# A change to a kernel

A Trainium2 kernel in raw Bass. Each change is traced through the code before it is run; then its result is given, and at the end why.

## The inputs

From the reference program:

~~~python
kernel_name = 'mk_decoder_postln_d1_seqx_r4_13d3c4'
~~~

The reference program's inputs, by name, type and shape:

~~~text
x: float32 [4, 1024, 256]
ctx_1024: float32 [4, 154, 256]
L0_attn_A_log: float32 [64]
L0_attn_B: float32 [64, 256]
L0_attn_C: float32 [256, 64]
L0_attn_D: float32 [256]
L0_attn_delta: float32 [256]
L0_attn_gamma: float32 [256]
L0_attn_beta: float32 [256]
L0_attn_freq_align: float32 [256]
L0_attn_reward: float32 [256]
L0_xattn_Wq: float32 [256, 256]
L0_xattn_Wkv: float32 [256, 512]
L0_xattn_Wout: float32 [256, 256]
L0_xattn_bout: float32 [256]
L0_ffn_w1_w: float32 [1024, 256]
L0_ffn_w1_s: float32 [1024]
L0_ffn_w2_w: float32 [1024, 256]
L0_ffn_w2_s: float32 [1024]
L0_ffn_h1_w: float32 [1024, 1024]
L0_ffn_h1_s: float32 [1024]
L0_ffn_h2_w: float32 [1024, 1024]
L0_ffn_h2_s: float32 [1024]
L0_ffn_w3_w: float32 [256, 1024]
L0_ffn_w3_s: float32 [256]
~~~

## The kernel

This version passes the check below. Parts that the changes do not touch are left out, as marked.

~~~python
import numpy as np
from contextlib import ExitStack
import concourse.bass as bass
from concourse import mybir
ALU = mybir.AluOpType
ACT = mybir.ActivationFunctionType
AX_X = mybir.AxisListType.X
F32 = mybir.dt.float32
F32R = mybir.dt.float32r
BF16 = mybir.dt.bfloat16
P = 128
B, L, D = 4, 1024, 256
NT = B * L // P
CH = L // P
NS = 64
M = 154
H, DH = 16, 16
HG = 4
NG = H // HG
IT = B * NG
KEYS = L + M
KP = 1184
KT = 10
F = 1024
# ... lines 25 to 29 left out
def tensors(nc, stack):
    def sb(name, shape, dtype=F32):
        return stack.enter_context(nc.sbuf_tensor(name, shape, dtype))
    def sem(name):
        return stack.enter_context(nc.semaphore(name))
    return sb, sem
def phase_convolution(nc, m, a):
    GR = 16
    NGR = D // GR
    RING = 4
    with ExitStack() as st:
        sb, sem = tensors(nc, st)
        U = sb("x_reversed", [P, NT, D])
        Y = sb("conv_out", [P, NT, D])
        TZ = sb("toeplitz", [P, RING, GR, P])
# ... lines 45 to 85 left out
        y_mm = sem("carry_matmul_done")
# ... lines 87 to 273 left out
        sb, sem = tensors(nc, st)
# ... lines 275 to 306 left out
def phase_projections(nc, m, a):
    SLOTS = 4
    with ExitStack() as st:
        sb, sem = tensors(nc, st)
# ... lines 311 to 319 left out
        ld = sem("weights_loaded")
        wsp = sem("weights_split")
        ones = sem("ones_ready")
# ... lines 323 to 334 left out
        done = [0] * SLOTS
        before = []
        for n, (kind, mt, c0, cols) in enumerate(plan):
# ... lines 338 to 341 left out
        def _(sp):
# ... lines 343 to 345 left out
            for n, (kind, mt, c0, cols) in enumerate(plan):
                s = n % SLOTS
                sp.wait_ge(p3, n + 1)
                for hg in range(2):
                    rows = parts[64 * hg:64 * hg + 64, s, :, :]
# ... lines 351 to 362 left out
        def _(gp):
# ... lines 364 to 374 left out
        def _(act):
# ... lines 376 to 397 left out
        def _(v):
# ... lines 399 to 412 left out
        def _(pe):
            pe.wait_ge(wsp, 4)
            for n, (kind, mt, c0, cols) in enumerate(plan):
# ... lines 416 to 418 left out
                xh, xl = (ch, cl) if kind == "c" else (m.x1h, m.x1l)
                for i, (kt, wt, xt) in enumerate((kt, wt, xt) for kt in range(2)
                                                 for wt, xt in ((wh, xl), (wl, xh), (wh, xh))):
                    mm = nc.tensor.matmul(m.ps[:, n % 4, 0:cols], wt[:, kt, w0:w0 + P], xt[:, kt, c0:c0 + cols],
                                          start=(i == 0), stop=(i == 5))
                mm.then_inc(qk_mm, 1)
            for n, (b, t, rows) in enumerate(v_plan):
                if n >= 4:
                    pe.wait_ge(v_cp, n - 3)
                if t < CH:
                    xh, xl, c0 = m.x1h, m.x1l, L * b + P * t
                else:
                    xh, xl, c0 = ch, cl, M * b + P * (t - CH)
                for i, (kt, wt, xt) in enumerate((kt, wt, xt) for kt in range(2)
                                                 for wt, xt in ((wh, xl), (wl, xh), (wh, xh))):
                    mm = nc.tensor.matmul(m.ps[0:rows, 4 + n % 4, 0:D], xt[:, kt, c0:c0 + rows],
                                          wt[:, kt, 2 * D:3 * D], start=(i == 0), stop=(i == 5))
                mm.then_inc(v_mm, 1)
# ... lines 437 to 439 left out
        for kt in range(4 * (c + 1)):
# ... lines 441 to 443 left out
def max_plan():
    units = []
    for h in range(HG):
        for i in range(CH):
# ... lines 448 to 454 left out
            units += [(h, i, c, pc) for c, pc in enumerate(chunks)]
    return units
TERMS = ((0, 0), (0, 1), (1, 0), (0, 2), (2, 0), (1, 1))
TR = 16 * len(TERMS)
# ... lines 459 to 470 stand in the diff
        mxp = sb("max_partial", [P, HG * CH, 3])
        negm = sb("minus_max", [P, HG * CH])
        rst = sb("minus_max_rest", [P, HG * CH])
        M3 = sb("minus_max_parts", [P, 3, HG * CH], BF16)
        MT = sb("minus_max_rows", [3 * HG * CH, P], BF16)
        ini = sem("constants_ready")
        ld = [sem(f"step_loaded_{s}") for s in range(S)]
        mr = [sem(f"max_rows_loaded_{s}") for s in range(S)]
# ... lines 479 to 481 left out
        t_mm = sem("small_transpose_done")
        mt_rd = sem("max_rows_ready")
        mw = sem("max_rows_written")
        s_mm = sem("score_pair_done")
        e_dn = sem("exp_pair_done")
        k_dn = sem("pair_masked")
        p_dn = sem("pv_step_done")
        o_cp = sem("pv_bank_read")
        r_dn = sem("inverse_ready")
        o_rd = sem("out_ready")
        turn = sem("waits_carried")
        o_wr = [sem(f"out_written_{c}") for c in range(2)]
        steps = score_plan()
# ... lines 495 to 511 stand in the diff
                for t, (pq, pk) in enumerate(TERMS):
                    sp.dma_start(Q[s][DH * t:DH * t + DH, :, :],
                                 m.q_dram[n, :, pq, :].rearrange("(h r) l -> r h l", r=DH)).then_inc(ld[s], 16)
                    sp.dma_start(K[s][DH * t:DH * t + DH, :, 0:KEYS],
                                 m.k_dram[n, :, pk, 0:KEYS].rearrange("(h r) l -> r h l", r=DH)).then_inc(ld[s], 16)
                sp.dma_start(V[s][:, 0:KT - 1, :],
                             m.v_dram[n, 0:P * (KT - 1), :].rearrange("(t p) c -> p t c", p=P)).then_inc(ld[s], 16)
                sp.dma_start(V[s][0:M - P, KT - 1, :],
                             m.v_dram[n, P * (KT - 1):P * (KT - 1) + M - P, :]).then_inc(ld[s], 16)
            def max_rows(n, s):
                sp.wait_ge(mt_rd, n + 1)
                sp.dma_start(m.max_dram[:, :], MT[:, :]).then_inc(mw, 16)
# ... lines 524 to 562 stand in the diff
        @blk.scalar
# ... lines 564 to 586 stand in the diff
                v.memset(K[s][TR:MR, :, :], 1.0).then_inc(ini, 1)
            v.sem_inc(o_rd, 1)
            v.wait_ge(ini, 1 + S)
            def unit(n, u):
                h, i, c, pieces = units[u]
                v.wait_ge(nat, n * NU + u + 1)
                width = pieces[-1][0] + pieces[-1][2]
                j = CH * h + i
                v.tensor_reduce(mxp[:, j, c:c + 1], m.ps[:, u % 2, 0:width], AX_X, ALU.max).then_inc(red, 1)
            def maximum(n):
                v.wait_ge(red, (n + 1) * NU)
                v.tensor_reduce(negm[:, :], mxp[:, :, :], AX_X, ALU.max, negate=True).then_inc(mx, 1)
                v.wait_ge(mx, n * 5 + 1)
                v.tensor_copy(M3[:, 0, :], negm[:, :]).then_inc(mx, 1)
                v.wait_ge(mx, n * 5 + 2)
                v.tensor_tensor(rst[:, :], negm[:, :], M3[:, 0, :], ALU.subtract).then_inc(mx, 1)
                v.wait_ge(mx, n * 5 + 3)
                v.tensor_copy(M3[:, 1, :], rst[:, :]).then_inc(mx, 1)
                v.wait_ge(mx, n * 5 + 4)
                v.tensor_tensor(M3[:, 2, :], rst[:, :], M3[:, 1, :], ALU.subtract).then_inc(mx, 1)
            def max_rows(n, s, use, first=False):
                v.wait_ge(t_mm, 1 if first else n * 3)
                if not first:
# ... lines 610 to 616 stand in the diff
                v.reciprocal(rc[:, :, :], q[:, :, :, DH]).then_inc(r_dn, 1)
                v.wait_ge(r_dn, 2 * n + c + 1)
                v.wait_ge(o_wr[c], n * 16 + 16)
                v.tensor_tensor(O[:, c, :, :, :], q[:, :, :, 0:DH],
                                rc[:, :, :].unsqueeze(3).to_broadcast([P, 4, HG, DH]), ALU.mult).then_inc(o_rd, 1)
            for u in range(NU):
# ... lines 623 to 645 stand in the diff
                    pe.wait_ge(red, n * NU + u - 1)
                bank = u % 2
                for col, k0, kn, masked in pieces:
                    mm = nc.tensor.matmul(m.ps[:, bank, col:col + kn], Q[s][0:TR, h, P * i:P * i + P],
                                          K[s][0:TR, h, k0:k0 + kn], start=True, stop=not masked)
                    if masked:
                        mm = nc.tensor.matmul(m.ps[:, bank, col + kn - P:col + kn], m.ident_bf[:, :],
                                              m.mask_bf[:, :], start=False, stop=True)
                mm.then_inc(nat, 1)
            def max_rows(n, first=False):
                pe.wait_ge(mx, n * 5 + 5)
                if not first:
# ... lines 658 to 689 stand in the diff
                if si in diag:
                    pe.wait_ge(k_dn, n * 2 * len(diag) + 2 * diag.index(si) + 2)
                first = kt == 0
                last = kt == KT - 1
                if first:
                    pe.wait_ge(o_cp, 2 * n + c + 1)
                if rows < P:
# ... lines 697 to 703 stand in the diff
            pe.wait_ge(ld[0], LOADS)
# ... lines 705 to 728 stand in the diff
        sb, sem = tensors(nc, st)
        w = sb("wout", [P, 2, D])
        wh = sb("wout_high", [P, 2, D], F32R)
        wl = sb("wout_low", [P, 2, D], F32R)
# ... lines 733 to 740 left out
        ld = sem("wout_loaded")
# ... lines 742 to 758 left out
        blk = st.enter_context(nc.Block())
        @blk.sync
        def _(sp):
            sp.dma_start(w[:, :, :], a["Wout"].rearrange("(k p) n -> p k n", p=P)).then_inc(ld, 16)
            def store(g):
                sp.wait_ge(x2r, 4 * g + 4)
                sp.dma_start(m.x2_dram[512 * g:512 * g + 512, :].rearrange("(t p) d -> p t d", p=P),
                             m.x1[:, 4 * g:4 * g + 4, :]).then_inc(x_wr, 16)
                sp.wait_ge(x_cp, 2 * g + 2)
                sp.dma_start(m.x2t_dram[:, 512 * g:512 * g + 512].rearrange("(k p) t -> p k t", p=P),
                             xt[:, g % 2, :, :]).then_inc(t_wr[g % 2], 16)
# ... lines 770 to 783 left out
        def _(gp):
# ... lines 785 to 788 left out
        def _(act):
# ... lines 790 to 808 left out
        def _(v):
# ... lines 810 to 837 left out
        def _(pe):
            def in_transposes(g):
                pe.wait_ge(o_ld[g % 2], 64 * (g // 2 + 1))
                for kt in range(2):
                    if g >= 1:
                        pe.wait_ge(ol_r, 2 * g - 1 + kt)
                    for q in range(4):
                        mm = nc.tensor.transpose(
                            m.ps[:, kt, P * q:P * q + P],
                            o[:, g % 2, q, 2 * kt:2 * kt + 2, :].rearrange("p g d -> p (g d)"), m.ident[:, :])
                    mm.then_inc(tr, 1)
            def out_transposes(g):
                for kt in range(2):
# ... lines 851 to 853 left out
                    for q in range(4):
                        mm = nc.tensor.transpose(m.ps[:, 6 + kt, P * q:P * q + P],
                                                 m.x1[:, 4 * g + q, P * kt:P * kt + P], m.ident[:, :])
                    mm.then_inc(x_tr, 1)
            pe.wait_ge(wsp, 2)
            in_transposes(0)
            for g in range(NB):
                if g + 1 < NB:
                    in_transposes(g + 1)
                pe.wait_ge(ol_r, 2 * g + 2)
                for j in range(2):
                    if g >= 2:
                        pe.wait_ge(z_r, 2 * g - 3 + j)
                    for q in range(2 * j, 2 * j + 2):
                        for i, (kt, x, y) in enumerate((kt, x, y) for kt in range(2)
                                                       for x, y in ((ol, wh), (oh, wl), (oh, wh))):
                            mm = nc.tensor.matmul(m.ps[:, 2 + 2 * (g % 2) + j, D * (q % 2):D * (q % 2) + D],
                                                  x[:, g % 2, kt, P * q:P * q + P], y[:, kt, :],
                                                  start=(i == 0), stop=(i == 5))
                    mm.then_inc(pj, 1)
                if g >= 1:
                    out_transposes(g - 1)
            out_transposes(NB - 1)
def weight_stream(nc, m, st, tag, jobs, done):
    RING = 2
# ... lines 879 to 900 stand in the diff
        sb, sem = tensors(nc, st)
        w1 = [sb(f"w1_{p}", [P, 2, F], F32R) for p in ("high", "low")]
        w2 = [sb(f"w2_{p}", [P, 2, F], F32R) for p in ("high", "low")]
        h1 = [sb(f"h1_{p}", [P, 8, F], F32R) for p in ("high", "low")]
        s1 = sb("w1_scale", [P, 8])
# ... lines 906 to 908 left out
        xh = sb("x2_high", [P, 2, 512], F32R)
        xl = sb("x2_low", [P, 2, 512], F32R)
        g = sb("silu_out", [P, 2, 512])
        h = sb("gated", [P, 2, 512])
        hh = sb("gated_high", [P, 2, 8, 512], F32R)
        hl = sb("gated_low", [P, 2, 8, 512], F32R)
        y = sb("gelu_out", [P, 4, 512])
        sc = sem("scales_loaded")
        w_dn = sem("weight_rows_split")
# ... lines 918 to 921 left out
        g_r = sem("silu_ready")
        h_r = sem("gated_ready")
        hh_r = sem("gated_high_ready")
        hl_r = sem("gated_low_ready")
        y_mm = sem("hidden_tile_done")
        y_r = sem("gelu_ready")
        y_wr = [sem(f"gelu_written_{i}") for i in range(4)]
        jobs = []
# ... lines 930 to 936 stand in the diff
            up(0, 0)
            with eng.Fori(0, NB // 2 - 1) as i:
                for p in range(2):
                    up(i * 2 + (p + 1), (p + 1) % 2)
                    down(i * 2 + p, p)
            up(NB - 1, 1)
            down(NB - 2, 0)
            down(NB - 1, 1)
        @blk.sync
        def _(sp):
            for t, n in ((s1, "w1_s"), (s2, "w2_s"), (s3, "h1_s")):
                sp.dma_start(t[:, :], a[n]).then_inc(sc, 16)
            sp.dma_start(x[:, :, :], m.x2t_dram[:, 0:512].rearrange("(k p) t -> p k t", p=P)).then_inc(x_ld, 16)
            w_sync(sp)
            x2t = m.x2t_dram.rearrange("(k p) (b t) -> b p k t", p=P, t=512)
            with sp.Fori(1, NB) as t:
                sp.wait_ge(x_lo, t)
                sp.dma_start(x[:, :, :], x2t[t, :, :, :]).then_inc(x_ld, 16)
        @blk.gpsimd
        def _(gp):
            gp.sem_inc(hl_r, 2)
            w_pool(gp)
            def up(t, p):
                for mt in range(8):
                    gp.wait_ge(hh_r, t * 8 + (mt + 1))
                    gp.tensor_tensor(hl[:, p, mt, :], h[:, mt % 2, :], hh[:, p, mt, :].bitcast(F32),
                                     ALU.subtract).then_inc(hl_r, 1)
            block_loop(gp, up, lambda t, p: None)
        @blk.scalar
        def _(act):
            act.sem_inc(y_r, 4)
            for s in range(4):
                act.sem_inc(y_wr[s], 16)
            act.wait_ge(sc, 48)
            def up(t, p):
                act.wait_ge(x_ld, t * 16 + 16)
                act.wait_ge(u_mm, t * 8)
                act.activation(xh[:, :, :], x[:, :, :], ACT.Copy).then_inc(x_hi, 1)
                def high(mt):
                    act.wait_ge(h_r, t * 8 + (mt + 3))
                    act.activation(hh[:, p, mt, :], h[:, mt % 2, :], ACT.Copy).then_inc(hh_r, 1)
                for mt in range(8):
                    act.wait_ge(u_mm, t * 8 + (mt + 1))
                    act.wait_ge(h_r, t * 8 + (mt + 1))
                    act.activation(g[:, mt % 2, :], m.ps[:, 2 * (mt % 2), :], ACT.Silu,
                                   scale=s1[:, mt:mt + 1]).then_inc(g_r, 1)
                    if mt:
                        high(mt - 1)
                high(7)
            def down(t, p):
                for mt in range(8):
                    s = mt % 4
                    act.wait_ge(y_mm, t * 8 + (mt + 1))
                    act.wait_ge(y_wr[s], t * 32 + 16 * (mt // 4 + 1))
                    act.activation(y[:, s, :], m.ps[:, 4 + s, :], ACT.Gelu, scale=s3[:, mt:mt + 1]).then_inc(y_r, 1)
                    act.wait_ge(y_r, t * 8 + (mt + 5))
                    act.dma_start(hd[t, mt, :, :], y[:, s, :]).then_inc(y_wr[s], 16)
            block_loop(act, up, down)
            for s in range(4):
                act.wait_ge(y_wr[s], NB * 32 + 16)
        @blk.vector
        def _(v):
            v.sem_inc(h_r, 2)
            w_vec(v)
            v.wait_ge(sc, 48)
            def up(t, p):
                v.wait_ge(x_hi, t + 1)
                v.tensor_tensor(xl[:, :, :], x[:, :, :], xh[:, :, :].bitcast(F32), ALU.subtract).then_inc(x_lo, 1)
                for mt in range(8):
                    v.wait_ge(g_r, t * 8 + (mt + 1))
                    v.wait_ge(hl_r, t * 8 + (mt + 1))
                    v.scalar_tensor_tensor(h[:, mt % 2, :], m.ps[:, 2 * (mt % 2) + 1, :], s2[:, mt:mt + 1],
                                           g[:, mt % 2, :], ALU.mult, ALU.mult).then_inc(h_r, 1)
# ... lines 1010 to 1036 stand in the diff
        sb, sem = tensors(nc, st)
        h2 = [sb(f"h2_{p}", [P, 8, F], F32R) for p in ("high", "low")]
        w3 = [sb(f"w3_{p}", [P, 8, D], F32R) for p in ("high", "low")]
        s4 = sb("h2_scale", [P, 8])
        s5 = sb("w3_scale", [P, D])
        hs = sb("hidden_rows", [P, 4, 512])
        hh = sb("hidden_high", [P, 2, 8, 512], F32R)
        hl = sb("hidden_low", [P, 2, 8, 512], F32R)
        g = sb("gelu2_out", [P, 2, 512])
        gh = sb("gelu2_high", [P, 8, 512], F32R)
        gl = sb("gelu2_low", [P, 8, 512], F32R)
# ... lines 1048 to 1054 left out
        w_dn = sem("weight_rows_split_e")
        r_ld = [sem(f"hidden_row_loaded_{i}") for i in range(4)]
        hh_r = sem("hidden_high_ready")
        hl_r = sem("hidden_low_ready")
        y_mm = sem("hidden2_tile_done")
        g_r = sem("gelu2_ready")
        gh_r = sem("gelu2_high_ready")
        gl_r = sem("gelu2_low_ready")
        o_mm = sem("w3_block_done")
        x_ld = sem("x2_tiles_loaded")
        z_m = sem("scaled_ready")
# ... lines 1066 to 1070 left out
        o_r = sem("out_tiles_ready")
        turn = sem("waits_carried_e")
        o_wr = sem("out_written")
        jobs = []
# ... lines 1075 to 1081 stand in the diff
        blk = st.enter_context(nc.Block())
        def block_loop(eng, body):
            with eng.Fori(0, NB // 2 - 1) as i:
                for p in range(2):
                    body(i * 2 + p, p, True)
            body(NB - 2, 0, True)
            body(NB - 1, 1, False)
        @blk.sync
        def _(sp):
            sp.sem_inc(o_wr, 16)
            sp.dma_start(s4[:, :], a["h2_s"]).then_inc(sc, 16)
            sp.dma_start(s5[:, :], a["w3_s"].partition_broadcast(P)).then_inc(sc, 16)
            def rows(t):
                for k in range(8):
                    sp.wait_ge(hl_r, t * 8 + (k + 1))
                    sp.dma_start(hs[:, k % 4, :], hd[t, k, :, :]).then_inc(r_ld[k % 4], 16)
            rows(0)
            w_sync(sp)
            def body(t, p, more):
                sp.wait_ge(z_a, t + 1)
                sp.dma_start(x2[:, :, :], x2d[t, :, :, :]).then_inc(x_ld, 16)
                if more:
                    rows(t + 1)
                sp.wait_ge(o_r, t * 4 + 4)
                sp.dma_start(od[t, :, :, :], z[:, :, :]).then_inc(o_wr, 16)
            block_loop(sp, body)
            sp.wait_ge(o_wr, 16 * NB + 16)
        @blk.gpsimd
        def _(gp):
            gp.sem_inc(gl_r, 2)
            gp.sem_inc(z_a, 1)
            w_pool(gp)
            def body(t, p, more):
                for mt in range(8):
                    gp.wait_ge(gh_r, t * 8 + (mt + 1))
                    gp.tensor_tensor(gl[:, mt, :], g[:, mt % 2, :], gh[:, mt, :].bitcast(F32),
                                     ALU.subtract).then_inc(gl_r, 1)
                gp.wait_ge(x_ld, t * 16 + 16)
                gp.wait_ge(z_m, t * 4 + 8)
                gp.tensor_tensor(z[:, :, :], z[:, :, :], x2[:, :, :], ALU.add).then_inc(z_a, 1)
            block_loop(gp, body)
        @blk.scalar
        def _(act):
            act.sem_inc(g_r, 4)
            def high(t, p, k):
                act.wait_ge(r_ld[k % 4], t * 32 + 16 * (k // 4 + 1))
                act.activation(hh[:, p, k, :], hs[:, k % 4, :], ACT.Copy).then_inc(hh_r, 1)
            for k in range(8):
                high(0, 0, k)
            act.wait_ge(sc, 32)
            def body(t, p, more):
                for mt in range(8):
                    act.wait_ge(y_mm, t * 8 + (mt + 1))
                    act.wait_ge(gl_r, t * 8 + (mt + 1))
                    act.activation(g[:, mt % 2, :], m.ps[:, mt % 4, :], ACT.Gelu, scale=s4[:, mt:mt + 1]).then_inc(g_r, 1)
                    if more:
                        high(t + 1, 1 - p, mt)
                act.wait_ge(ba, t * 4 + 4)
                act.activation(sd[:, :], mv[:, :, 1], ACT.Sqrt, bias=m.eps[:, 0:1]).then_inc(sq, 1)
            block_loop(act, body)
        @blk.vector
        def _(v):
            v.sem_inc(hl_r, 4)
            v.sem_inc(z_m, 4)
            def low(t, p, k):
                v.wait_ge(hh_r, t * 8 + (k + 1))
                v.tensor_tensor(hl[:, p, k, :], hs[:, k % 4, :], hh[:, p, k, :].bitcast(F32),
                                ALU.subtract).then_inc(hl_r, 1)
            for k in range(8):
                low(0, 0, k)
            w_vec(v)
            v.wait_ge(sc, 32)
            def body(t, p, more):
                for mt in range(8):
                    v.wait_ge(g_r, t * 8 + (mt + 5))
                    v.tensor_copy(gh[:, mt, :], g[:, mt % 2, :]).then_inc(gh_r, 1)
                    if more:
                        low(t + 1, 1 - p, mt)
                v.wait_ge(o_mm, t + 1)
                v.wait_ge(o_wr, t * 16 + 16)
                for q in range(4):
                    v.tensor_tensor(z[:, q, :], m.ps[:, 4 + q, 0:D], s5[:, :], ALU.mult).then_inc(z_m, 1)
# ... lines 1164 to 1167 left out
                v.sem_inc(turn, 1)
# ... lines 1169 to 1172 left out
                v.wait_ge(rr, t + 1)
                for q in range(4):
                    v.tensor_scalar(z[:, q, :], z[:, q, :], mv[:, q, 0:1], rs[:, q:q + 1], ALU.subtract,
                                    ALU.mult).then_inc(o_r, 1)
# ... lines 1177 to 1201 stand in the diff
        def sb(name, shape, dtype=F32):
            return st.enter_context(nc.sbuf_tensor(name, shape, dtype))
        m.ps = st.enter_context(nc.psum_tensor("psum", [P, 8, 512], F32))
        m.ident = sb("ident", [P, P])
# ... lines 1206 to 1209 left out
        m.q_dram = nc.dram_tensor("q_scratch", [IT, HG * DH, 3, L], BF16).ap()
        m.k_dram = nc.dram_tensor("k_scratch", [IT, HG * DH, 3, KP], BF16).ap()
        m.v_dram = nc.dram_tensor("v_scratch", [IT, KT * P, HG * 32], F32).ap()
        m.o_dram = nc.dram_tensor("o_scratch", [IT, 2, P, 4, HG * DH], F32).ap()
# ... lines 1214 to 1217 left out
        with ExitStack() as st1:
# ... lines 1219 to 1221 left out
            with ExitStack() as st2:
                m.x1h = st2.enter_context(nc.sbuf_tensor("x1t_high", [P, 2, B * L], F32R))
                m.x1l = st2.enter_context(nc.sbuf_tensor("x1t_low", [P, 2, B * L], F32R))
# ... lines 1225 to 1268 left out
~~~

## The check

Each version is built for the chip and then run in the instruction-level simulator with its race detector on. The run must end, and the outputs must be finite and agree with the reference within bounds. A version can fail by a data race, a semaphore race, a deadlock, NaN or inf, wrong values, a read of memory that it has not written, or a refusal by the build. The simulator fills memory that was never written with NaN and refuses most reads of bytes that still belong to an earlier tile. The race detector takes semaphore waits and drains, with what follows from them, as order. Queue order serves between TensorE's matmuls and transposes, except in the row-tile case below; on another engine it does not order a compute instruction's write after an earlier compute instruction's read, whatever the distance. It also counts as data races, when nothing orders them, two engines on one PSUM bank and 32-partition quadrant, reads included; two matmuls from different row tiles of one tiling mode into one bank and quadrant; and two Pool instructions in which different Q7 cores both read or both write the same 16 partitions, the cores being counted from each operand's start partition. A wait on an engine's compute instruction covers its earlier compute instructions. Most reads of SBUF or PSUM bytes last written under another tensor's name are refused, padding included.

## Change 1, to the kernel above

~~~diff
--- before.py
+++ after.py
@@ -459,12 +459,16 @@
 MR = TR + 3
 def phase_attention(nc, m, a):
     S = 3
+    RP = 8
+    AHEAD = 2
+    ROT = 6
+    UPS = 4
     with ExitStack() as st:
         sb, sem = tensors(nc, st)
         Q = [sb(f"q_rows_{s}", [MR, HG, L], BF16) for s in range(S)]
         K = [sb(f"k_rows_{s}", [MR, HG, KP], BF16) for s in range(S)]
         V = [sb(f"v_rows_{s}", [P, KT, HG * 32]) for s in range(S)]
-        PR = sb("probabilities", [P, 4, 2, 512])
+        PR = sb("probabilities", [P, RP, 2, 512])
         OT = sb("out_transposed", [P, 2, 512])
         O = sb("out_heads", [P, 2, 4, HG, DH])
         rc = sb("denominator_inverse", [P, 4, HG])
@@ -495,17 +499,21 @@
         units = max_plan()
         NU, NSP = len(units), len(steps)
         NSC = 2 * NSP
-        MAXED = 14
+        assert NU == UPS * NSP
+        MAXED = NSP - ROT
         LOADS = 16 * 14
         diag = [si for si, (c, kt, rows, off) in enumerate(steps) if kt < CH and kt >= 4 * c]
-        def unit_range(si):
-            return range(NU * si // MAXED, NU * (si + 1) // MAXED) if si < MAXED else range(0)
+        def units_at(si, more, more2):
+            ahead, u = (1, UPS * (si + ROT)) if si < MAXED else (2, UPS * (si - MAXED))
+            return [(ahead, u + k) for k in range(UPS)] if (more if ahead == 1 else more2) else []
         blk = st.enter_context(nc.Block())
         def loop(eng, body):
-            with eng.Fori(0, (IT - 1) // S) as i:
-                for s in range(S):
-                    body(i * S + s, s, i, True)
-            body(IT - 1, (IT - 1) % S, (IT - 1) // S, False)
+            body(0, 0, 0, True, True, True)
+            with eng.Fori(0, (IT - 4) // S) as i:
+                for j in range(S):
+                    body(i * S + (j + 1), (j + 1) % S, i + (j + 1) // S, False, True, True)
+            for n in range(IT - 3, IT):
+                body(n, n % S, n // S, False, n < IT - 1, n < IT - 2)
         @blk.sync
         def _(sp):
             def load(n, s):
@@ -524,39 +532,39 @@
                 sp.wait_ge(mw, n * 16 + 16)
                 sp.dma_start(Q[s][TR:MR, :, :].rearrange("o h l -> o (h l)"),
                              m.max_dram.rearrange("(o k) p -> o (k p)", o=3)).then_inc(mr[s], 16)
-            def step(n, s, i, more, load_more):
-                if load_more:
-                    sp.wait_ge(p_dn, n * NSP + 2)
+            def store(n, c):
+                sp.wait_ge(o_rd, 2 * n + (c + 2))
+                sp.dma_start(m.o_dram[n, c, :, :, :],
+                             O[:, c, :, :, :].rearrange("p q h d -> p q (h d)")).then_inc(o_wr[c], 16)
+            def body(n, s, use, first, more, more2):
+                if more2:
+                    sp.wait_ge(p_dn, n * NSP + 4)
                     load(n + 2, (s + 2) % S)
-                for c in range(2):
-                    sp.wait_ge(o_rd, 2 * n + c + 2)
-                    sp.dma_start(m.o_dram[n, c, :, :, :],
-                                 O[:, c, :, :, :].rearrange("p q h d -> p q (h d)")).then_inc(o_wr[c], 16)
-                    if c == 0 and more:
-                        max_rows(n + 1, (s + 1) % S)
+                if not first:
+                    store(n - 1, 1)
+                store(n, 0)
+                if more:
+                    max_rows(n + 1, (s + 1) % S)
             for c in range(2):
                 sp.sem_inc(o_wr[c], 16)
             load(0, 0)
             load(1, 1)
             max_rows(0, 0)
-            with sp.Fori(0, 4) as i:
-                for s in range(S):
-                    step(i * S + s, s, i, True, True)
-            for n in range(12, IT):
-                step(n, n % S, n // S, n < IT - 1, n < IT - 2)
+            loop(sp, body)
+            store(IT - 1, 1)
             for c in range(2):
                 sp.wait_ge(o_wr[c], 16 * IT + 16)
         @blk.gpsimd
         def _(gp):
             gp.memset(mxp[:, :, :], LOWEST).then_inc(ini, 1)
-            def body(n, s, i, more):
+            def body(n, s, use, first, more, more2):
                 for d, si in enumerate(diag):
                     c, kt, rows, off = steps[si]
                     for pr in range(2):
                         u = 2 * si + pr
                         gp.wait_ge(e_dn, n * NSC + u + 3)
                         gp.sem_inc(turn, 1)
-                        blk_ = PR[:, u % 4, :, off:off + P]
+                        blk_ = PR[:, u % RP, :, off:off + P]
                         gp.affine_select(out=blk_, in_=blk_, compare_op=ALU.is_ge, fill=0.0, base=0,
                                          pattern=[[0, 2], [1, P]], channel_multiplier=-1).then_inc(k_dn, 1)
             loop(gp, body)
@@ -564,23 +572,25 @@
         def _(act):
             act.sem_inc(e_dn, 2)
             act.sem_inc(o_cp, 1)
-            def body(n, s, i, more):
-                def out_copy(c):
-                    act.wait_ge(p_dn, n * NSP + (6 if c == 0 else NSP) + 2)
-                    act.wait_ge(t_mm, 3 * n + 1 + c)
-                    act.activation(OT[:, c, :], m.ps[:, 6, :], ACT.Copy).then_inc(o_cp, 1)
+            def out_copy(n, c):
+                act.wait_ge(p_dn, n * NSP + ((6 if c == 0 else NSP) + 4))
+                act.wait_ge(t_mm, n * 3 + (c + 1))
+                act.activation(OT[:, c, :], m.ps[:, 6, :], ACT.Copy).then_inc(o_cp, 1)
+            def body(n, s, use, first, more, more2):
                 for si, (c, kt, rows, off) in enumerate(steps):
                     for pr in range(2):
                         u = 2 * si + pr
-                        act.wait_ge(s_mm, n * NSC + u + 1)
-                        act.wait_ge(p_dn, n * NSP + si + 1)
+                        act.wait_ge(s_mm, n * NSC + (u + 1))
+                        act.wait_ge(p_dn, n * NSP + (si + 1))
                         b0 = 2 + 2 * (u % 2)
-                        act.activation(PR[0:rows, u % 4, :, off:512], m.ps[0:rows, b0:b0 + 2, off:512],
+                        act.activation(PR[0:rows, u % RP, :, off:512], m.ps[0:rows, b0:b0 + 2, off:512],
                                        ACT.Exp).then_inc(e_dn, 1)
-                    if si == 6:
-                        out_copy(0)
-                out_copy(1)
+                        if pr == 0 and si == 5 + AHEAD:
+                            out_copy(n, 0)
+                        if pr == 0 and si == AHEAD - 1 and not first:
+                            out_copy(n - 1, 1)
             loop(act, body)
+            out_copy(IT - 1, 1)
         @blk.vector
         def _(v):
             for s in range(S):
@@ -610,7 +620,7 @@
                     ps_, pu = (s - 1) % S, use if s else use - 1
                     v.wait_ge(mr[ps_], (pu + 1) * 16)
                 v.tensor_copy(MT[:, :], m.ps[0:3 * HG * CH, 7, 0:P // 2].bitcast(BF16)).then_inc(mt_rd, 1)
-            def normalise(n, c, more):
+            def normalise(n, c, more=True):
                 v.wait_ge(t_mm, n * 3 + (2 if c == 0 else 4 if more else 3))
                 q = m.ps[:, 7, :].rearrange("p (q h e) -> p q h e", q=4, h=HG)
                 v.wait_ge(o_rd, 2 * n + c + 1)
@@ -623,23 +633,25 @@
                 unit(0, u)
             maximum(0)
             max_rows(0, 0, 0, first=True)
-            def body(n, s, i, more):
+            for u in range(UPS * ROT):
+                unit(1, u)
+            def body(n, s, use, first, more, more2):
                 for si in range(NSP):
-                    if more:
-                        for u in unit_range(si):
-                            unit(n + 1, u)
-                        if si == MAXED - 1:
-                            maximum(n + 1)
-                        if si == MAXED:
-                            s1 = (s + 1) % S
-                            max_rows(n + 1, s1, i + (1 if s == S - 1 else 0))
+                    for ahead, u in units_at(si, more, more2):
+                        unit(n + ahead, u)
+                    if si == 2 and not first:
+                        normalise(n - 1, 1)
                     if si == 8:
-                        normalise(n, 0, more)
-                normalise(n, 1, more)
+                        normalise(n, 0)
+                    if si == MAXED - 1 and more:
+                        maximum(n + 1)
+                    if si == MAXED and more:
+                        max_rows(n + 1, (s + 1) % S, use + (s + 1) // S)
             loop(v, body)
+            normalise(IT - 1, 1, more=False)
         @blk.tensor
         def _(pe):
-            pe.sem_inc(p_dn, 2)
+            pe.sem_inc(p_dn, 4)
             def unit(n, u, s, first=False):
                 h, i, c, pieces = units[u]
                 if not first or u >= 2:
@@ -658,32 +670,31 @@
                     pe.wait_ge(o_rd, 2 * n)
                 nc.tensor.transpose(m.ps[0:3 * HG * CH, 7, 0:P // 2].bitcast(BF16),
                                     M3[:, :, :].rearrange("p a b -> p (a b)"), m.ident_bf[:, :]).then_inc(t_mm, 1)
-            def out_rows(n, c, more):
-                pe.wait_ge(o_cp, 2 * n + c + 2)
+            def out_rows(n, c, last=False):
+                pe.wait_ge(o_cp, 2 * n + (c + 2))
                 if c == 0:
                     pe.wait_ge(mt_rd, n + 1)
                     pe.wait_ge(o_rd, 2 * n + 1)
-                elif more:
+                elif last:
+                    pe.wait_ge(o_rd, 2 * n + 2)
+                else:
                     pe.wait_ge(mt_rd, n + 2)
-                else:
-                    pe.wait_ge(o_rd, 2 * n + 2)
                 for q in range(4):
                     mm = nc.tensor.transpose(m.ps[:, 7, P * q:P * q + P], OT[:, c, P * q:P * q + P], m.ident[:, :])
                 mm.then_inc(t_mm, 1)
-            def scores(n, si, s, use):
+            def scores(n, si, s, use, pr):
                 c, kt, rows, off = steps[si]
-                if si == 0:
-                    pe.wait_ge(mr[s], (use + 1) * 16)
-                for pr in range(2):
-                    u = 2 * si + pr
-                    pe.wait_ge(e_dn, n * NSC + u + 1)
-                    b0 = 2 + 2 * (u % 2)
-                    for j in range(2):
-                        mm = nc.tensor.matmul(m.ps[0:rows, b0 + j, off:512],
-                                              K[s][:, 2 * pr + j, P * kt:P * kt + rows],
-                                              Q[s][:, 2 * pr + j, 512 * c + off:512 * c + 512],
-                                              start=True, stop=True)
-                    mm.then_inc(s_mm, 1)
+                if si == 0 and pr == 0:
+                    pe.wait_ge(mr[s], use * 16 + 16)
+                u = 2 * si + pr
+                pe.wait_ge(e_dn, n * NSC + (u + 1))
+                b0 = 2 + 2 * (u % 2)
+                for j in range(2):
+                    mm = nc.tensor.matmul(m.ps[0:rows, b0 + j, off:512],
+                                          K[s][:, 2 * pr + j, P * kt:P * kt + rows],
+                                          Q[s][:, 2 * pr + j, 512 * c + off:512 * c + 512],
+                                          start=True, stop=True)
+                mm.then_inc(s_mm, 1)
             def pv(n, si, s):
                 c, kt, rows, off = steps[si]
                 pe.wait_ge(e_dn, n * NSC + 2 * si + 4)
@@ -697,7 +708,7 @@
                     pe.sem_inc(turn, 1)
                 for h in range(HG):
                     mm = nc.tensor.matmul(m.ps[32 * h:32 * h + 32, 6, off:512], V[s][0:rows, kt, 32 * h:32 * h + 32],
-                                          PR[0:rows, (2 * si + h // 2) % 4, h % 2, off:512],
+                                          PR[0:rows, (2 * si + h // 2) % RP, h % 2, off:512],
                                           start=first, stop=last, tile_position=(0, 32 * h))
                 mm.then_inc(p_dn, 1)
             pe.wait_ge(ini, 1 + S)
@@ -705,24 +716,37 @@
             for u in range(NU):
                 unit(0, u, 0, first=True)
             max_rows(0, first=True)
-            def body(n, s, i, more):
-                s1 = (s + 1) % S
-                if more:
-                    pe.wait_ge(ld[s1], (i + 1 + (1 if s == S - 1 else 0)) * LOADS)
+            pe.wait_ge(ld[1], LOADS)
+            for u in range(UPS * ROT):
+                unit(1, u, 1)
+            for si in range(AHEAD):
+                for pr in range(2):
+                    scores(0, si, 0, 0, pr)
+            def body(n, s, use, first, more, more2):
+                def scores_ahead(si, pr):
+                    if si + AHEAD < NSP:
+                        scores(n, si + AHEAD, s, use, pr)
+                    elif more:
+                        scores(n + 1, si + AHEAD - NSP, (s + 1) % S, use + (s + 1) // S, pr)
                 for si in range(NSP):
-                    scores(n, si, s, i)
-                    if more:
-                        for u in unit_range(si):
-                            unit(n + 1, u, s1)
-                        if si == MAXED:
-                            max_rows(n + 1)
-                    if si:
-                        pv(n, si - 1, s)
+                    todo = units_at(si, more, more2)
+                    if si == MAXED and more2:
+                        pe.wait_ge(ld[(s + 2) % S], (use + (s + 2) // S) * LOADS + LOADS)
+                    scores_ahead(si, 0)
+                    for ahead, u in todo[:UPS // 2]:
+                        unit(n + ahead, u, (s + ahead) % S)
+                    scores_ahead(si, 1)
+                    pv(n, si, s)
+                    for ahead, u in todo[UPS // 2:]:
+                        unit(n + ahead, u, (s + ahead) % S)
+                    if si == 2 and not first:
+                        out_rows(n - 1, 1)
                     if si == 8:
-                        out_rows(n, 0, more)
-                pv(n, NSP - 1, s)
-                out_rows(n, 1, more)
+                        out_rows(n, 0)
+                    if si == MAXED and more:
+                        max_rows(n + 1)
             loop(pe, body)
+            out_rows(IT - 1, 1, last=True)
 def phase_output(nc, m, a):
     NB = NT // 4
     with ExitStack() as st:
@@ -879,22 +903,50 @@
     sb, sem = tensors(nc, st)
     width = jobs[0][0].shape[1]
     stage = sb(f"weight_stage_{tag}", [P, RING, width])
+    low_max = sb(f"low_max_{tag}", [P, len(jobs)])
+    low_any = sb(f"low_any_{tag}", [P, 1])
+    ones = sb(f"ones_{tag}", [P, 1])
+    needed = sb(f"low_needed_{tag}", [1, 1], mybir.dt.int32)
     s_ld = [sem(f"weight_rows_loaded_{tag}_{i}") for i in range(RING)]
     s_hi = sem(f"weight_high_ready_{tag}")
+    s_fl = sem(f"low_max_chain_{tag}")
+    s_sum = sem(f"low_sum_done_{tag}")
+    s_nd = sem(f"low_needed_ready_{tag}")
     def sync(sp):
         for n, (rows, hi, lo) in enumerate(jobs):
             if n >= RING:
                 sp.wait_ge(done, n - RING + 1)
             sp.dma_start(stage[:, n % RING, 0:rows.shape[1]], rows).then_inc(s_ld[n % RING], 16)
     def vector(v):
+        def low_maximum(n):
+            v.wait_ge(done, n + 1)
+            v.tensor_reduce(low_max[:, n:n + 1], jobs[n][2].bitcast(F32), AX_X, ALU.max,
+                            apply_absolute_value=True).then_inc(s_fl, 1)
+        v.memset(ones[:, :], 1.0).then_inc(s_fl, 1)
         for n, (rows, hi, lo) in enumerate(jobs):
             v.wait_ge(s_ld[n % RING], 16 * (n // RING + 1))
             v.tensor_copy(hi, stage[:, n % RING, 0:rows.shape[1]]).then_inc(s_hi, 1)
+            if n:
+                low_maximum(n - 1)
+        low_maximum(len(jobs) - 1)
+        v.wait_ge(s_fl, len(jobs) + 1)
+        v.tensor_reduce(low_any[:, :], low_max[:, :], AX_X, ALU.max).then_inc(s_fl, 1)
+        v.wait_ge(s_fl, len(jobs) + 2)
+        v.tensor_scalar(low_any[:, :], low_any[:, :], 0.0, None, ALU.is_gt).then_inc(s_fl, 1)
+        v.wait_ge(s_sum, 1)
+        v.tensor_copy(needed[:, :], m.ps[0:1, 7, 0:1]).then_inc(s_nd, 1)
     def gpsimd(gp):
         for n, (rows, hi, lo) in enumerate(jobs):
             gp.wait_ge(s_hi, n + 1)
             gp.tensor_tensor(lo, stage[:, n % RING, 0:rows.shape[1]], hi.bitcast(F32), ALU.subtract).then_inc(done, 1)
-    return sync, vector, gpsimd
+    def low_needed(pe):
+        pe.wait_ge(s_fl, len(jobs) + 3)
+        nc.tensor.matmul(m.ps[0:1, 7, 0:1], low_any[:, :], ones[:, :], start=True, stop=True).then_inc(s_sum, 1)
+        pe.wait_ge(s_nd, 1)
+        return pe.value_load(needed[0:1, 0:1], min_val=0, max_val=P)
+    return sync, vector, gpsimd, low_needed
+def passes(kts, high, low, with_low):
+    return [(kt, wi, xx) for kt in kts for wi, xx in ((0, low),) + (((1, high),) if with_low else ()) + ((0, high),)]
 def phase_ffn_first(nc, m, a):
     NB = 8
     with ExitStack() as st:
@@ -930,7 +982,7 @@
         for name, w in (("w1_T", w1), ("w2_T", w2), ("h1_T", h1)):
             for k in range(a[name].shape[0] // P):
                 jobs.append((a[name][P * k:P * k + P, :], w[0][:, k, :], w[1][:, k, :]))
-        w_sync, w_vec, w_pool = weight_stream(nc, m, st, "a", jobs, w_dn)
+        w_sync, w_vec, w_pool, low_needed = weight_stream(nc, m, st, "a", jobs, w_dn)
         hd = m.h_dram.rearrange("(k p) (b t) -> b k p t", p=P, t=512)
         blk = st.enter_context(nc.Block())
         def block_loop(eng, up, down):
@@ -1010,27 +1062,40 @@
             block_loop(v, up, lambda t, p: None)
         @blk.tensor
         def _(pe):
-            def up(t, p):
+            def up(t, p, with_low):
                 pe.wait_ge(x_lo, t + 1)
                 for mt in range(8):
                     pe.wait_ge(h_r, t * 8 + (mt + 1))
+                    todo = passes(range(2), xh, xl, with_low)
                     for j, w in enumerate((w1, w2)):
-                        for i, (kt, wi, xx) in enumerate((kt, wi, xx) for kt in range(2)
-                                                         for wi, xx in ((0, xl), (1, xh), (0, xh))):
+                        for i, (kt, wi, xx) in enumerate(todo):
                             mm = nc.tensor.matmul(m.ps[:, 2 * (mt % 2) + j, :], w[wi][:, kt, P * mt:P * mt + P],
-                                                  xx[:, kt, :], start=(i == 0), stop=(i == 5))
+                                                  xx[:, kt, :], start=(i == 0), stop=(i == len(todo) - 1))
                     mm.then_inc(u_mm, 1)
-            def down(t, p):
+            def down(t, p, with_low):
                 pe.wait_ge(hl_r, t * 8 + 10)
+                todo = passes(range(8), hh, hl, with_low)
                 for mt in range(8):
                     pe.wait_ge(y_r, t * 8 + (mt + 1))
-                    for i, (kt, wi, xx) in enumerate((kt, wi, xx) for kt in range(8)
-                                                     for wi, xx in ((0, hl), (1, hh), (0, hh))):
+                    for i, (kt, wi, xx) in enumerate(todo):
                         mm = nc.tensor.matmul(m.ps[:, 4 + mt % 4, :], h1[wi][:, kt, P * mt:P * mt + P],
-                                              xx[:, p, kt, :], start=(i == 0), stop=(i == 23))
+                                              xx[:, p, kt, :], start=(i == 0), stop=(i == len(todo) - 1))
                     mm.then_inc(y_mm, 1)
-            pe.wait_ge(w_dn, len(jobs))
-            block_loop(pe, up, down)
+            def later(with_low):
+                with pe.Fori(0, NB // 2 - 1) as i:
+                    for p in range(2):
+                        up(i * 2 + (p + 1), (p + 1) % 2, with_low)
+                        down(i * 2 + p, p, with_low)
+                up(NB - 1, 1, with_low)
+                down(NB - 2, 0, with_low)
+                down(NB - 1, 1, with_low)
+            pe.wait_ge(w_dn, 4)
+            up(0, 0, True)
+            needed = low_needed(pe)
+            with pe.If(needed > 0):
+                later(True)
+            with pe.Else():
+                later(False)
 def phase_ffn_second(nc, m, a, out):
     NB = 8
     with ExitStack() as st:
@@ -1075,7 +1140,7 @@
         for name, w in (("h2_T", h2), ("w3_T", w3)):
             for k in range(8):
                 jobs.append((a[name][P * k:P * k + P, :], w[0][:, k, :], w[1][:, k, :]))
-        w_sync, w_vec, w_pool = weight_stream(nc, m, st, "b", jobs, w_dn)
+        w_sync, w_vec, w_pool, low_needed = weight_stream(nc, m, st, "b", jobs, w_dn)
         hd = m.h_dram.rearrange("(k p) (b t) -> b k p t", p=P, t=512)
         x2d = m.x2_dram.rearrange("(b t p) d -> b p t d", p=P, t=4)
         od = out.rearrange("(b t p) d -> b p t d", p=P, t=4)
@@ -1177,25 +1242,32 @@
             block_loop(v, body)
         @blk.tensor
         def _(pe):
-            def body(t, p, more):
-                pe.wait_ge(hl_r, t * 8 + 12)
-                for mt in range(8):
-                    pe.wait_ge(g_r, t * 8 + (mt + 1))
-                    for i, (kt, wi, xx) in enumerate((kt, wi, xx) for kt in range(8)
-                                                     for wi, xx in ((0, hl), (1, hh), (0, hh))):
-                        mm = nc.tensor.matmul(m.ps[:, mt % 4, :], h2[wi][:, kt, P * mt:P * mt + P],
-                                              xx[:, p, kt, :], start=(i == 0), stop=(i == 23))
-                    mm.then_inc(y_mm, 1)
-                pe.wait_ge(z_m, t * 4 + 4)
-                for kt in range(8):
-                    pe.wait_ge(gl_r, t * 8 + (kt + 3))
-                    for q in range(4):
-                        for i, (xx, wi) in enumerate(((gl, 0), (gh, 1), (gh, 0))):
-                            mm = nc.tensor.matmul(m.ps[:, 4 + q, 0:D], xx[:, kt, P * q:P * q + P], w3[wi][:, kt, :],
-                                                  start=(kt == 0 and i == 0), stop=(kt == 7 and i == 2))
-                mm.then_inc(o_mm, 1)
-            pe.wait_ge(w_dn, len(jobs))
-            block_loop(pe, body)
+            def blocks(with_low):
+                def body(t, p, more):
+                    pe.wait_ge(hl_r, t * 8 + 12)
+                    todo = passes(range(8), hh, hl, with_low)
+                    for mt in range(8):
+                        pe.wait_ge(g_r, t * 8 + (mt + 1))
+                        for i, (kt, wi, xx) in enumerate(todo):
+                            mm = nc.tensor.matmul(m.ps[:, mt % 4, :], h2[wi][:, kt, P * mt:P * mt + P],
+                                                  xx[:, p, kt, :], start=(i == 0), stop=(i == len(todo) - 1))
+                        mm.then_inc(y_mm, 1)
+                    pe.wait_ge(z_m, t * 4 + 4)
+                    for kt in range(8):
+                        pe.wait_ge(gl_r, t * 8 + (kt + 3))
+                        todo = passes([kt], gh, gl, with_low)
+                        for q in range(4):
+                            for i, (_, wi, xx) in enumerate(todo):
+                                mm = nc.tensor.matmul(m.ps[:, 4 + q, 0:D], xx[:, kt, P * q:P * q + P],
+                                                      w3[wi][:, kt, :], start=(kt == 0 and i == 0),
+                                                      stop=(kt == 7 and i == len(todo) - 1))
+                    mm.then_inc(o_mm, 1)
+                block_loop(pe, body)
+            needed = low_needed(pe)
+            with pe.If(needed > 0):
+                blocks(True)
+            with pe.Else():
+                blocks(False)
 def build(nc, a, out):
     m = Mem()
     with ExitStack() as st:
~~~

### Trace

1. Diff, hunk by hunk.
- Attention constants: `RP = 8`, `AHEAD = 2`, `ROT = 6`, `UPS = 4`; `PR` goes from 4 to 8 slots (+16 KiB).
- Units and loop: `units_at`, `MAXED = NSP - ROT`; body 0 is peeled, then `Fori`, then three tail bodies.
- Sync: `store` is split, and `load(n + 2)` is gated by `p_dn`.
- Pool: slots `u % RP`.
- Scalar: `out_copy` moves into later steps and the next item; banks 6, `OT`, `o_cp`, `t_mm`.
- Vector: `normalise(n - 1, 1)` is deferred; a unit prologue is added.
- Tensor: `p_dn` starts at 4, scores run two steps ahead, `out_rows` is deferred.
- `weight_stream`: new `low_max`, `low_any`, `ones`, `needed`; semaphores `s_fl`, `s_sum`, `s_nd`; bank 7; `vector` gains a tail, and `low_needed` is new.
- FFN first: PE runs `up(0, 0, True)`, then `low_needed`, then If/Else.
- FFN second: PE runs `low_needed`, then If/Else.

2. Unit counts. Widths per i are 282, 410, 538, 666, 794, 922, 1050, 1178, which at 512 per chunk give 1+1+2+2+2+2+3+3 = 16; times 4 heads, NU = 64. `out_copy` places the c=0 steps at 6, and c=1 has 8+2 = 10, so NSP = 16 and the assert 64 == 4*16 holds. MAXED = 10. Steps 0..9 take units 24..63 of n+1, and steps 10..15 take units 0..23 of n+2. The prologue does units 0..23 of item 1. Items are 0, then 12 by Fori (1..12), then 13, 14, 15. Each unit runs once.

3. Can `PR` be overwritten early? Step si reuses the slots of step si-4. ACT waits `p_dn >= 16n + si + 1`; with 4 initial increments this means si-3 PV steps of this item, so PV si-4 has finished. Enough.

4. Bank 6. `out_copy(n, 0)` waits `p_dn >= 16n + 10`, which is 6 PVs. PV step 6 waits `o_cp >= 2n + 2`, initial 1 plus 2n plus that copy. Does ACT block PE? ACT reaches the copy after exp 14. PE in iteration 5 issues scores 14 and 15 (the latter waits for `e_dn >= 32n + 16`, exps 0..13) and then PV 5. All of it is reachable.

5. Bank 7 and `t_mm`. The sequence is max_rows(0)=1, out_rows(0,0)=2, max_rows(1)=3, out_rows(0,1)=4, out_rows(1,0)=5. `normalise` waits 3n+2 and 3n+4, and 3n+3 for the last item; these match. `out_rows(n, 1)` waits `mt_rd >= n + 2`, so the max rows are copied out first; that copy follows normalise(n,0) in `o_rd` terms through `pe.wait_ge(o_rd, 2 * n)` for n+1. For item 15, `o_rd >= 32` covers normalise(15,0). OT slot 1 is rewritten after `t_mm >= 3n + 2`, while its old reader is count 3n+1.

6. Input slots. `load(n + 2)` writes slot (n-1)%3 after `p_dn >= 16n + 4`, all PVs of n-1; scores and units of n-1 precede those on PE. PE waits `ld[(s + 2) % S]` at step 10, before the first unit of n+2. For n=0 this is ld[2] at 224. `mxp` for n+2 is written after `maximum(n + 1)`, whose read is followed by `v.wait_ge(mx, n * 5 + 1)`. The attention rewrite shows no fault in the printed lines.

7. Space. New tensors in `weight_stream` are [P,12] or [P,16] fp32 plus three of 4 bytes, under 200 bytes. For FFN second the printed items are h2 65536, w3 16384, s4 32, s5 1024, hs 8192, hh+hl 65536, g 4096, gh+gl 32768, stage 8192: 201760 bytes. `z` and `x2` hold 1024 fp32 each, giving 209952; ident adds 512, giving 210464 against about 208 KiB. The small remaining ones are left out, so the total cannot be completed; growth is tiny.

8. Operands of the check. `low_any` and `ones` are fp32 in SBUF, the output is bank 7 row 0, and VectorE reads PSUM into int32 SBUF. PE waits `s_nd` before `value_load`. `s_fl` counts: memset 1, 12 reductions reach 13 = `len(jobs) + 1`, the second reduce 14, is_gt 15 = `len(jobs) + 3`. They agree. Jobs: 2 + 2 + 8 = 12.

9. Does the FFN-first `s_sum` wait ever get met? The only increment is in `low_needed`: `.then_inc(s_sum, 1)`. PE's order is `pe.wait_ge(w_dn, 4)`, `up(0, 0, True)`, `needed = low_needed(pe)`. So `s_sum` comes after the whole of `up(0, 0)`.

10. `up(0, 0)` opens with `pe.wait_ge(x_lo, t + 1)`, that is `x_lo >= 1`. Its increment is Vector's `xl` subtraction, `.then_inc(x_lo, 1)`, inside Vector's `up`. Vector's program is `v.sem_inc(h_r, 2)`, `w_vec(v)`, `v.wait_ge(sc, 48)`, then the `up` bodies through `block_loop(v, up, ...)`.

11. `w_vec` is the new `vector`, and its last wait is `v.wait_ge(s_sum, 1)`. Vector therefore stands there before its first `up`, and PE stands at `x_lo >= 1`. Could an initial increment of `x_lo` exist elsewhere? The printed sync, Pool and Scalar blocks contain none; sync's `sp.wait_ge(x_lo, t)` guards overwriting x with block t at t=1 and also counts from zero. Even with `x_lo` satisfied, the third tile waits `h_r >= 3`, while only 2 are preset and the third comes from Vector's `scalar_tensor_tensor`, again after `w_vec`. Two independent edges close the cycle.

12. Rest of the vector stream: stage loads, `done` from Pool and `s_fl` all progress, so Vector does arrive at the `s_sum` wait. Before the change that wait did not exist, and `w_vec` returned on its own.

13. FFN second: PE calls `low_needed` first with no earlier wait on Vector, and Vector does `low(0, 0, k)` before `w_vec`. Hence no such cycle there, though the run does not reach it.

14. Weighing. The attention phase traces clean. The circular wait in FFN first holds on every schedule: PE needs `x_lo` from Vector, Vector needs `s_sum` from PE. The forecast is that the run stops in the first FFN phase with both engines waiting for ever.

Verdict before the run: it deadlocks (chance of passing: 3 in 100).

### Result

The version deadlocked.

~~~text
DeadlockException: Deadlock detected!
simulate(): machine quiescent with 14 timeline(s) still parked — deadlock:
  Core 0: PE waits for DVE, DVE waits for PE.
  The program has branches, so an instruction said to be still to come may never run.
  Core 0: PE is stuck at I-11049 (EventSemaphore, just before kernel.py:1072): x2_low_ready (Sem196) is 0 and must be >= 1. DVE I-10891 (TensorTensor, kernel.py:1056) would add 1, but comes 2 instructions after I-10888, where DVE is stuck; 3 more instructions 
~~~

## Trying a fix

Step 11 found it: PE's `x2_low_ready` (0, needs 1) is the `x_lo` wait in `up(0, 0, True)`; DVE's I-10888 is likely `s_sum`, the message being cut. `low_needed(pe)` must precede that call; Vector finishes `w_vec` before its first `up` anyway.

~~~diff
--- before.py
+++ after.py
@@ -1091,6 +1091,6 @@
                 down(NB - 1, 1, with_low)
             pe.wait_ge(w_dn, 4)
+            needed = low_needed(pe)
             up(0, 0, True)
-            needed = low_needed(pe)
             with pe.If(needed > 0):
                 later(True)
~~~

PE's `low_needed` waits only for `s_fl` 15 and `s_nd` 1, both reachable in Vector's stream: `s_fl` 15 before its `s_sum` wait, `s_nd` 1 once PE's matmul has raised `s_sum`. Vector then leaves `w_vec` and supplies `x_lo` and `h_r`. Bank 7 is read before PE passes `s_nd`, and only `down` reuses it. Counts and space are unchanged. The risk is in what the deadlock hid: the branch with loops inside, the second FFN phase, and values. Chance of passing: 84 in 100.

The patched version passed the check.

The run confirms that with `low_needed(pe)` first both FFN phases finish with accepted values in the simulator; the patched version was not run on a chip. The patch cures the cycle. It gives up the change's start of `up(0, 0, True)` after 4 jobs: that call now follows all 12, as Vector's stream already forced. The try's "must precede" is too strong: the `s_sum` wait, with its copy, could instead stand after Vector's first `up` in this phase.

## Why change 1 failed

The deciding rule, from the code, is that an engine's stream stops at an unmet wait, so an increment behind it never comes. A chip would hang too: the Trainium skill's page on debugging hangs lists an unsatisfiable set of semaphore waits as a usual cause. The passing kernel had no `s_sum`, so `w_vec` needed nothing from PE.

The trace in hindsight. The forecast of a deadlock was right, and steps 9 to 11 decided it. Step 7 rested on left-out lines for `z` and `x2`; the first result settles that the build accepted the space and operands and that the run got past attention. Step 13 found no such cycle in the second FFN phase, which the failing run did not reach; the patched version ran through that phase and passed.

To carry over. When a helper in one engine's stream gains a wait on another engine, find where that other engine issues the increment and list every wait before it that depends, directly or through further engines, on what the first engine issues only later in its own stream.
